# A change to a kernel

A Trainium2 kernel in raw Bass. Each change is traced through the code before it is run; then its result is given, and at the end why.

## The inputs

From the reference program:

~~~python
kernel_name = 'mk_macaron_d1_jaxref_r8_2dbc9f'
~~~

The reference program's inputs, by name, type and shape:

~~~text
L0_attn_q: float32 [2, 512, 512]
L0_attn_w_qkv: float32 [6144, 512]
L0_attn_w_dense: float32 [512, 4096]
L0_ffn_gate_w: float32 [16, 512]
L0_ffn_w_gate_up: float32 [16, 256, 512]
L0_ffn_w_down: float32 [16, 512, 128]
L0_ffn_shared_w_gate_up: float32 [1024, 512]
L0_ffn_shared_w_down: float32 [512, 512]
~~~

## The kernel

This version passes the check below. Parts that the changes do not touch are left out, as marked.

~~~python
from contextlib import ExitStack
from collections import namedtuple
import concourse.bass as bass
from concourse import mybir
F32 = mybir.dt.float32
F32R = mybir.dt.float32r
U32 = mybir.dt.uint32
I32 = mybir.dt.int32
ALU = mybir.AluOpType
ACT = mybir.ActivationFunctionType
AX_X = mybir.AxisListType.X
P = 128
BATCH, SEQ, HID = 2, 512, 512
TOK = BATCH * SEQ
TT = TOK // P
HC = HID // P
NEXP, INTER = 16, 128
NSH = 4
HALF = TT // BATCH
SLOTS = NSH * BATCH
BEFORE = 4
TILES = (2 * TOK + NEXP * (P - 1)) // P
WORDS = TILES // 4 + 1
EARLY_TILES = 7
LOADED_HALF = NEXP // 2 * 16
ROUNDED = 12582912.0
DOWN_ORDER = (0, 1, 2, 3, 4, 6, 5, 7)
DOWN_AT = {s: DOWN_ORDER.index(s) for s in DOWN_ORDER}
EARLY = (1, 8)
RING = 4
GU = HC * 2 * INTER
FRONT = 2 * INTER
FW = GU + HID
KV, G, D = 8, 4, 128
ST = SEQ // P
SCORE_SCALE = float(D) ** -0.5
MASKED = -1.0e30
EPS = 1e-5
TRI = [P * i * (i + 1) // 2 for i in range(ST + 1)]
COL = [0, 512, 896, 1152]
PARTS = ((0, 0), (0, 1), (1, 0))
PRODUCTS = ("a11", "s2", "s3", "a22", "a12", "s1", "s4")
WEIGHT = {"a11": "b11", "s2": "t2", "s3": "t3", "a22": "t4", "a12": "b21", "s1": "t1", "s4": "b22"}
BLOCK = {"a11": (0, 0), "s2": (0, 1), "s3": (1, 1), "a22": (1, 0), "a12": (0, 0), "s1": (1, 1), "s4": (0, 1)}
FRESH = ("a11", "a12", "s1")
NP = len(PRODUCTS)
LEFT = ("a11", "a12", "a22", "s2", "s1", "s3", "s4")
RIGHT = ("b11", "t2", "t3", "t1", "t4", "b21", "b22")
SUMS = ("s3", "s1", "s2", "s4")
DONE = (-8, -7, -5, -3, -1, 0, 2, 4)
LAST = ("a11", "a12", "s2", "s1", "s3", "s4", "a22")
AHEAD_TILES = (2, 3)
LAST_BANK = {"a11": 3, "s2": 3, "s3": 3, "a22": 3, "a12": 2, "s1": 5, "s4": 5}
def build(nc, x_in, ffn_w, gate_w, wq, wkv, wd, out):
    keep = ExitStack()
    with keep:
        def sb(name, shape, dt, stack=keep):
            return stack.enter_context(nc.sbuf_tensor(name, shape, dt))
        def pair(name, shape, stack=keep):
            return [sb(f"{name}_hi", shape, F32R, stack), sb(f"{name}_lo", shape, F32R, stack)]
        def sem(name):
            return keep.enter_context(nc.semaphore(name))
        def sems(prefix, names):
            return namedtuple("Sems", names)(*[sem(f"{prefix}_{n}") for n in names.split()])
        bank = [keep.enter_context(nc.psum_tensor(f"bank{i}", [P, 512], F32)) for i in range(8)]
# ... lines 66 to 145 left out
            def left_block(i, parities):
                block = pair(f"left0_{i}_{len(parities)}{parities[0]}", [P, 2 * P], st)
                for b in parities:
                    left0[b][i] = block
# ... lines 150 to 173 left out
        x_rows = nc.dram_tensor("x_rows", [TILES * P, HID], F32).ap()
        y_rows = nc.dram_tensor("y_rows", [TILES * P, HID], F32).ap()
        loaded = sems("loaded", "x0 x1 x2 x3 gate q kv d")
        consts = sems("consts", "mem ident below earlier counts fold ranks zero causal0 causal")
        NORMS = 3
# ... lines 179 to 183 left out
        once = sems("once", "gate_hi gate_lo cleared")
        ffn = [sems(f"ffn{n}", "gu_hi gu_lo dn_hi dn_lo g_mm u_mm silu mul act_hi act_lo d_mm added")
               for n in range(2)]
        moe = [sems(f"moe{n}", "weights x_mm x_out gu_mm silu mul h_mm h_out y_mm y_out added")
# ... lines 188 to 195 left out
        def wait(eng, s, value):
            if isinstance(value, int) and value <= 0:
                return
            eng.wait_ge(s, value)
# ... lines 200 to 202 left out
        def ab_of(s):
            return ab[0 if s == SLOTS - 1 else s % 2]
        def down_weights(e):
            return wdn_late if e == NSH - 1 else wdn
        def norm_bank(n, t):
            if n == 1:
                return t
            return 1 if (n, t) == (2, 1) else 4 + t % 4
        def copies(n, k, count):
            return 16 * (n * len(range(k, TILES, RING)) + count)
        def places(eng, it, loads=False):
            word = eng.value_load(tile_w[0:1, bass.ds(it, 1)], min_val=0, max_val=NEXP ** (RING + 2) - 1)
            at = [(word >> 4 * k & NEXP - 1) * FW for k in range(RING + 2)]
            if not loads:
                return at, None
            return at, [((word >> 4 * k + 3 & 1) + 1) * LOADED_HALF for k in range(RING + 2)]
        def tile_steps(step):
            for j in range(TILES + 1):
                step(j // RING, j % RING)
        def next_word(it, k):
            return k == RING - 1 and it < TILES // RING
        def exists(s, first, last):
            return first <= s <= last if isinstance(s, int) else True
        def att_slots(eng, slot):
            for k in range(8):
                slot(0, k)
            with eng.Fori(1, KV - 1) as g:
                for k in range(8):
                    slot(g, k)
            for k in range(8 + 1):
                slot(KV - 1, k)
        def att_tail(slot, first, last):
            for k in range(8 + first, 8 + last + 1):
                slot(KV - 1, k)
        UNITS = KV * BATCH * G
# ... lines 238 to 250 left out
        def quad_of(g, k):
            return 2 * g + (k - 5) // 4
        def left(i, head_pair, b):
            return left1[i] if head_pair else left0[b][i]
        def last_read(i, g, k, head_pair):
            quad = 2 * g + (k - 1) // 4
            b = (k - 1) // 4 % 2
            back = 1 if head_pair or left0[0][i] is left0[1][i] else 2
            return NP * (quad - back) + PRODUCTS.index(i) + 1
        def evacuated(g, k):
            quad, r = 2 * g + k // 4, k % 4
            if r == 0:
                return att.left_lo, 2 * NP * (quad - 1) + NP + 1
            if r == 1:
                return att.left_sum, 2 * len(SUMS) * quad
            if r == 2:
                return att.left_lo, 2 * NP * quad + 1
            return att.left_sum, 2 * len(SUMS) * quad + len(SUMS)
        PROJ_AHEAD = 4
        QPOS = (0, 1, 3, 5)
        def qpos(u, r, among=QPOS):
            return r if isinstance(u, int) and u >= UNITS - G else among[r]
        XPOS = (None, 2, 4, 6)
        def first_cuts(cut, first=0, last=2 + G):
            flat = "p c d -> p (c d)"
            for n, (w, raw) in enumerate([(wks, raw_kv[:, 0]), (wvs, raw_kv[:, 1])]
                                         + [(wqs[r], raw_q[:, r]) for r in range(G)]):
                if first <= n < last:
                    cut(w[0][:].rearrange(flat), w[1][:].rearrange(flat), raw.rearrange(flat), n + 1)
        def cuts(g, k, cut):
            flat = "p c d -> p (c d)"
            base = 6 + 6 * g
            if exists(8 * g + k, 0, UNITS - 9):
                if k == 3:
                    cut(wks[0][:].rearrange(flat), wks[1][:].rearrange(flat), raw_kv[:, 0].rearrange(flat), base + 1)
                    cut(wvs[0][:].rearrange(flat), wvs[1][:].rearrange(flat), raw_kv[:, 1].rearrange(flat), base + 2)
                if 4 <= k <= 7:
                    r = k - 4
                    cut(wqs[r][0][:].rearrange(flat), wqs[r][1][:].rearrange(flat), raw_q[:, r].rearrange(flat),
                        base + 3 + r)
        @block.sync
        def _(sp):
            xv = x_in.rearrange("(t p) h -> p t h", p=P)
            def load_x(pair_at):
                s = (loaded.x0, loaded.x1, loaded.x2, loaded.x3)[pair_at]
                part = slice(2 * pair_at, 2 * pair_at + 2)
                sp.dma_start(x[:, part, :], xv[:, part, :]).then_inc(s, 16)
            def load_shared(n, e):
                f = ffn[n]
                if e >= 2:
                    sp.wait_ge(f.dn_hi, e - 1)
                    sp.wait_ge(f.dn_lo, e - 1)
                sp.dma_start(raw_w[e % 2][:], ffn_w[NEXP + e]).then_inc(raw_loaded[e % 2], 16)
            def load_tile(n, it, k):
                j = 4 * it + k
                wait(sp, moe[n].x_mm, j - RING + 1)
                sp.dma_start(xn[:, k, :], x_rows[bass.ds(j * P, P), :]).then_inc(tile_in[k], 16)
            def store_tile(n, it, k):
                j = 4 * it + k
                sp.wait_ge(moe[n].y_out, j + 1)
                sp.dma_start(y_rows[bass.ds(j * P, P), :], xn[:, RING + k, :]).then_inc(tile_out[k], 16)
# ... lines 312 to 330 left out
                def load_expert(e):
                    sp.dma_start(experts[:, e * FW:(e + 1) * FW], ffn_w[e]).then_inc(moe[n].weights, 16)
# ... lines 333 to 387 left out
            for t in range(TT):
                sp.wait_ge(ffn[1].added, HALF * BEFORE + t + 1)
                sp.dma_start(out[t * P:(t + 1) * P, :], x[:, t, :]).then_inc(stored, 16)
            sp.wait_ge(stored, TT * 16)
        @block.gpsimd
        def _(pool):
# ... lines 394 to 401 left out
            nc.gpsimd.affine_select(out=ident[:], in_=ident[:], compare_op=ALU.not_equal, fill=1.0, base=0,
                                    pattern=[[-1, P]], channel_multiplier=1).then_inc(consts.ident, 1)
            nc.gpsimd.affine_select(out=below_f, in_=below_f, compare_op=ALU.is_gt, fill=0.0, base=0,
                                    pattern=[[1, P]], channel_multiplier=-1).then_inc(consts.below, 1)
            nc.gpsimd.affine_select(out=earlier[:], in_=earlier[:], compare_op=ALU.is_gt, fill=0.0, base=0,
                                    pattern=[[1, NEXP], [-1, NEXP]], channel_multiplier=0).then_inc(consts.earlier, 1)
            for m in range(2):
                wait(pool, consts.fold, m)
                nc.gpsimd.affine_select(out=fold[:], in_=fold[:], compare_op=ALU.not_equal, fill=1.0, base=-m * NEXP,
                                        pattern=[[-1, NEXP]], channel_multiplier=1).then_inc(consts.fold, 1)
            nc.gpsimd.tensor_copy(counts[:], counts_i[:]).then_inc(consts.counts, 1)
            def low_gu(n, e):
                pool.wait_ge(ffn[n].gu_hi, e + 1)
                nc.gpsimd.tensor_tensor(wgu[1][:].rearrange("p c k i -> p (c k i)"), raw_w[e % 2][:, 0:GU],
                                        wgu[0][:].bitcast(F32).rearrange("p c k i -> p (c k i)"),
                                        ALU.subtract).then_inc(ffn[n].gu_lo, 1)
            def low_dn(n, e):
                pool.wait_ge(ffn[n].dn_hi, e + 1)
                nc.gpsimd.tensor_tensor(wdn[1][:], raw_w[e % 2][:, GU:FW], wdn[0][:].bitcast(F32),
                                        ALU.subtract).then_inc(ffn[n].dn_lo, 1)
            def routed(n):
                base = n * TILES
                def back(par, at, count):
                    pool.wait_ge(tile_part.back_hi, base + count)
                    nc.gpsimd.tensor_tensor(tback[par][1][:], experts[:, bass.ds(at + FRONT, GU - FRONT)],
                                            tback[par][0][:].bitcast(F32),
                                            ALU.subtract).then_inc(tile_part.back_lo, 1)
                def step(it, k):
                    nonlocal at
                    j, par = 4 * it + k, k % 2
                    if j <= TILES - 2:
                        back(1 - par, at[k + 2], j + 2)
                    if next_word(it, k):
                        at, _ = places(pool, it + 1)
                pool.wait_ge(route[n].table, 1)
                at, _ = places(pool, 0)
                back(0, at[1], 1)
                low_dn(n, BEFORE // 2)
                tile_steps(step)
            def feed_forward(n):
                if n == 1:
                    low_gu(n, 0)
                pool.wait_ge(route[n].rows, 1)
                if n == 0:
                    pool.wait_ge(once.cleared, 16)
                for t in range(TT):
                    for m in range(2):
                        nc.gpsimd.indirect_dma_start(
                            out=x_rows, out_offset=bass.IndirectOffsetOnAxis(ap=rows[:, t, m:m + 1], axis=0),
                            in_=xn[:, t, :], in_offset=None).then_inc(route[n].scattered, 16)
                routed(n)
                for k in range(RING):
                    pool.wait_ge(tile_out[k], copies(n + 1, k, 0))
                pool.wait_ge(moe[n].y_mm, TILES)
                for t in range(TT):
                    for m in range(2):
                        nc.gpsimd.indirect_dma_start(
                            out=yg[:, t, m, :], out_offset=None, in_=y_rows,
                            in_offset=bass.IndirectOffsetOnAxis(ap=rows[:, t, m:m + 1], axis=0)
                        ).then_inc(gathered[t], 16)
                    if n == 0 and t == HALF + 1:
                        pool.wait_ge(moe[n].added, 2 * HALF)
                        first_cuts(low_part, 0, G)
            def slot(g, k):
                u = 8 * g + k
                r = k % 4
                if exists(u, 0, UNITS - 1):
                    for i in (3, 2, 0, 1):
                        if i == 3:
                            wait(pool, att.inv, u + 1)
                        s = sp_[k % 2][:, TRI[i]:TRI[i + 1]]
                        nc.gpsimd.tensor_tensor(s, s, pinv[k % 2][:, i:i + 1].to_broadcast([P, P * (i + 1)]),
                                                ALU.mult).then_inc(att.normed, 1)
                if 2 <= k <= 6:
                    rights(g, k)
                cuts(g, k, low_part)
            def rights(g, k):
                def low(i):
                    n = RIGHT.index(i)
                    pool.wait_ge(att.right_hi, NP * g + n + 1)
                    if i in ("t1", "t2", "t3", "t4"):
                        pool.wait_ge(att.right_sum, 4 * g + ("t1", "t3", "t2", "t4").index(i) + 1)
                    nc.gpsimd.tensor_tensor(right[i][1][:], raw_b[i], right[i][0][:].bitcast(F32),
                                            ALU.subtract).then_inc(att.right_lo, 1)
                def combined(i, a, b):
                    nc.gpsimd.tensor_tensor(raw_b[i], raw_b[a], raw_b[b], ALU.subtract).then_inc(att.right_sum, 1)
# ... lines 488 to 504 left out
            def low_part(hi, lo, raw, count):
                wait(pool, att.w_hi, count)
                nc.gpsimd.tensor_tensor(lo, raw, hi.bitcast(F32), ALU.subtract).then_inc(att.w_lo, 1)
            feed_forward(0)
            pool.wait_ge(ffn[0].act_lo, SLOTS)
            first_cuts(low_part, G)
            nc.gpsimd.memset(causal[:], 0.0).then_inc(consts.causal0, 1)
# ... lines 512 to 517 left out
        def _(act):
            def roots(n, h):
                act.wait_ge(norm[n].var, 2 * h + 1 if n == 2 else h + 1)
                part = slice(HALF * h, HALF * h + HALF)
                nc.scalar.activation(root[:, part], rvar[:, part], ACT.Sqrt).then_inc(norm[n].root, 1)
            def scaled(n, h):
                act.wait_ge(norm[n].var, 2 * h + 2)
                for t in range(HALF * h, HALF * h + HALF):
                    nc.scalar.activation(xn[:, t, :], x[:, t, :], ACT.Identity, bias=newt[:, t:t + 1],
                                         scale=rstd[:, t:t + 1]).then_inc(norm[n].mul, 1)
            def turned_norm(n, h):
                for t in range(HALF * h, HALF * h + HALF):
                    act.wait_ge(norm[n].transposed, t + 1)
                    nc.scalar.activation(xnT[0][:, :, t * P:(t + 1) * P],
                                         bank[norm_bank(n, t)][:].rearrange("p (c t) -> p c t", c=HC),
                                         ACT.Copy).then_inc(norm[n].hi, 1)
            def router(n):
                for b in range(BATCH):
                    act.wait_ge(route[n].logits, b + 1)
                    nc.scalar.activation(logT[b], bank[1 + 2 * b][0:2 * NEXP, :],
                                         ACT.Copy).then_inc(route[n].out, 1)
            def weigh(n):
                act.wait_ge(route[n].sub, 1)
                nc.scalar.activation(ratio[:], below_top[:], ACT.Exp).then_inc(route[n].exp, 1)
            def cut_gu(n, e):
                f = ffn[n]
                act.wait_ge(raw_loaded[e % 2], 16 * (n * NSH // 2 + e // 2 + 1))
                wait(act, f.u_mm, 2 * e)
                nc.scalar.activation(wgu[0][:].rearrange("p c k i -> p (c k i)"), raw_w[e % 2][:, 0:GU],
                                     ACT.Copy).then_inc(f.gu_hi, 1)
            def cut_dn(n, e):
                f = ffn[n]
                if e < NSH - 1:
                    wait(act, f.d_mm, 4 * 2 * e)
                nc.scalar.activation(down_weights(e)[0][:], raw_w[e % 2][:, GU:FW], ACT.Copy).then_inc(f.dn_hi, 1)
            def gate(n, s):
                f = ffn[n]
                act.wait_ge(f.g_mm, s + 1)
                wait(act, f.act_lo, s - 1)
                if s == 1:
                    act.wait_ge(route[n].turned, 1)
                nc.scalar.activation(sg[s % 2][:], bank[s % 2][:], ACT.Silu).then_inc(f.silu, 1)
            def high(n, s):
                f = ffn[n]
                act.wait_ge(f.mul, s + 1)
                wait(act, f.d_mm, 4 * (s - 1))
                nc.scalar.activation(ab_of(s)[0][:], sg[s % 2][:], ACT.Copy).then_inc(f.act_hi, 1)
            def shared(n, first, last):
                for s in range(first, last):
                    gate(n, s)
                    if s % 2 and s // 2 + 1 < NSH:
                        cut_gu(n, s // 2 + 1)
                    if s == SLOTS - 3:
                        cut_dn(n, NSH - 1)
                    high(n, s)
                    if s == 2:
                        cut_dn(n, 1)
            def routed(n):
                m = moe[n]
                base = n * TILES
                def turned(par, count):
                    act.wait_ge(m.x_mm, count)
                    nc.scalar.activation(xT[par][0][:].rearrange("p c t -> p (c t)"), bank[2 + par][:],
                                         ACT.Copy).then_inc(m.x_out, 1)
                def front(at):
                    nc.scalar.activation(tfront[0][:], experts[:, bass.ds(at, FRONT)],
                                         ACT.Copy).then_inc(tile_part.front_hi, 1)
                def back(par, at, there):
                    act.wait_ge(m.weights, there)
                    nc.scalar.activation(tback[par][0][:], experts[:, bass.ds(at + FRONT, GU - FRONT)],
                                         ACT.Copy).then_inc(tile_part.back_hi, 1)
                def step(it, k):
                    nonlocal at, there
                    j, par = 4 * it + k, k % 2
                    if j <= TILES - 2:
                        back(1 - par, at[k + 2], there[k + 2] if n == 0 and j < EARLY_TILES else 2 * LOADED_HALF)
                    if j <= TILES - 2:
                        turned(1 - par, j + 2)
                    if j >= 1:
                        act.wait_ge(m.h_mm, j)
                        nc.scalar.activation(hT[:], bank[4 + 1 - par][:, 0:P],
                                             ACT.Copy).then_inc(m.h_out, 1)
                    if j <= TILES - 2:
                        act.wait_ge(tile_part.front_mm, base + j + 1)
                        front(at[k + 2])
                    if next_word(it, k):
                        at, there = places(act, it + 1, loads=True)
                    if exists(j, 0, TILES - 1):
                        act.wait_ge(m.gu_mm, j + 1)
                        nc.scalar.activation(ht[:], bank[par][:, 0:INTER], ACT.Silu).then_inc(m.silu, 1)
                act.wait_ge(route[n].table, 1)
                at, there = places(act, 0, loads=True)
                back(0, at[1], there[1] if n == 0 else 2 * LOADED_HALF)
                act.wait_ge(ffn[n].dn_lo, BEFORE // 2)
                front(at[1])
                turned(0, 1)
                cut_dn(n, BEFORE // 2)
                tile_steps(step)
            def high_part(hi, lo, raw, count):
                nc.scalar.activation(hi, raw, ACT.Copy).then_inc(att.w_hi, 1)
            def attention():
                def high_parts(g, k):
                    u = 8 * g + k
                    if k == 3 and exists(u, 0, UNITS - 9):
                        act.wait_ge(loaded.kv, 16 * (g + 2))
                        act.wait_ge(att.proj_mm, PROJ_AHEAD + 7 * (2 * g) + XPOS[2] + 1)
                    if 4 <= k <= 7 and exists(u, 0, UNITS - 9):
                        act.wait_ge(loaded.q, 16 * (g + 2))
                        act.wait_ge(att.proj_mm, PROJ_AHEAD + 7 * (2 * g + (k - 1) // 4) + QPOS[(k - 1) % 4] + 1)
                    for i in {2: ("b11",), 3: ("t2", "t3"), 4: ("t1",), 5: ("t4", "b21"), 6: ("b22",)}.get(k, ()):
                        right_hi(g, i)
                    cuts(g, k, high_part)
                def right_hi(g, i):
                    if i == "b11":
                        act.wait_ge(loaded.d, 16 * (g + 1))
                    if i in ("t1", "t2", "t3", "t4"):
                        act.wait_ge(att.right_sum, 4 * g + ("t1", "t3", "t2", "t4").index(i) + 1)
                    used = {w: n for n, w in enumerate(WEIGHT[p] for p in PRODUCTS)}[i]
                    wait(act, att.o_mm, NP * (2 * g - 1) + used + 1)
                    nc.scalar.activation(right[i][0][:], raw_b[i], ACT.Copy).then_inc(att.right_hi, 1)
                def left_hi(g, k, i, src):
                    head_pair, b = ((k - 1) // 2) % 2, (k - 1) // 4 % 2
                    quad = 2 * g + (k - 1) // 4
                    if i in SUMS:
                        act.wait_ge(att.left_sum, len(SUMS) * (2 * quad + head_pair) + SUMS.index(i) + 1)
                    wait(act, att.o_mm, last_read(i, g, k, head_pair))
                    nc.scalar.activation(left(i, head_pair, b)[0][:], src, ACT.Copy).then_inc(att.left_hi, 1)
                def heads(g, k):
                    u = 8 * g + k
                    act.wait_ge(att.pv_mm, u)
                    if k % 2:
                        wait(act, att.left_lo, NP * (4 * g + k // 2))
                        nc.scalar.activation(first_o[:], bank[1][:], ACT.Copy)
                        left_hi(g, k, "a11", bank[1][:, 0:2 * P])
# ... lines 652 to 657 left out
                def turned_hi(u, n, lo_col, hi_col, b):
                    act.wait_ge(att.t_mm, 3 * u + n + 1)
                    if n == 0:
                        wait(act, att.pv_mm, u)
                    if n == 2:
                        nc.scalar.activation(pT_last[:], bank[b][:, hi_col - lo_col:hi_col - lo_col + P], ACT.Copy)
                    nc.scalar.activation(pT[0][:, lo_col:hi_col], bank[b][:, 0:hi_col - lo_col],
                                         ACT.Copy).then_inc(att.t_hi, 1)
                def query(src):
                    nc.scalar.activation(q_first[:], src[:, 0:P], ACT.Copy)
                    nc.scalar.activation(qT[0][:, P:], src[:, P:], ACT.Copy).then_inc(att.proj_hi, 1)
                def key(b):
                    nc.scalar.activation(k_first[b][:], bank[0][:, 0:P], ACT.Copy)
                    nc.scalar.activation(kT[b][0][:], bank[0][:], ACT.Copy).then_inc(att.proj_hi, 1)
                def value(b):
                    nc.scalar.activation(v_last[b][:], bank[0][:, 3 * P:], ACT.Copy)
                    nc.scalar.activation(vv[b][0][:, 0:3, :].rearrange("p c d -> p (c d)"), bank[0][:, 0:3 * P],
                                         ACT.Copy).then_inc(att.proj_hi, 1)
# ... lines 676 to 728 left out
            def feed_forward(n):
                if n == 0:
                    roots(2 * n, 0)
                if n == 1:
                    turned_norm(2 * n, 0)
                    act.wait_ge(att.o_mm, NP * (2 * KV - 1) + 1)
                cut_gu(n, 0)
                if n == 0:
                    turned_norm(2 * n, 0)
                if n == 0:
                    act.wait_ge(loaded.gate, 16)
                    nc.scalar.activation(gw[:, :, 0, :], gw_raw[:], ACT.Copy).then_inc(once.gate_hi, 1)
                roots(2 * n, 1)
                if n == 1:
                    scaled(2 * n, 1)
                cut_dn(n, 0)
                turned_norm(2 * n, 1)
                shared(n, 0, 1)
                router(n)
                shared(n, 1, 2)
                weigh(n)
                shared(n, 2, BEFORE)
                gate(n, BEFORE)
                routed(n)
                high(n, BEFORE)
                shared(n, BEFORE + 1, SLOTS - 2)
                if n == 0:
                    act.wait_ge(loaded.kv, 16)
                    first_cuts(high_part, 0, 2)
                shared(n, SLOTS - 2, SLOTS - 1)
                if n == 0:
                    act.wait_ge(loaded.q, 16)
                    first_cuts(high_part, 2)
                gate(n, SLOTS - 1)
                if n == 0:
                    roots(1, 0)
                high(n, SLOTS - 1)
# ... lines 766 to 772 left out
        def _(dve):
            def statistics(n, h, between=None):
# ... lines 775 to 778 left out
                def then(ins):
                    count[0] += 1
                    ins.then_inc(norm_chain, 1)
                    dve.wait_ge(norm_chain, count[0])
                if n == 1:
                    dve.wait_ge(ffn[0].added, HALF * (BEFORE + 1 + h))
                if n == 2:
                    dve.wait_ge(att.added, NP * (2 * KV - 1) + (LAST.index('s4') + 1 if h else 0))
# ... lines 787 to 803 left out
            def statistics_ahead():
                dve.wait_ge(att.added, NP * (2 * KV - 1) - 1)
                for t in AHEAD_TILES:
                    nc.vector.bn_stats(stats[:, t, :], x[:, t, :]).then_inc(norm_chain, 1)
# ... lines 808 to 822 left out
            def normalise(n, h):
                scaled(n, h, statistics(n, h))
            def turned_norm(n, h, first=0, last=HALF):
                s = norm[n]
                for t in range(HALF * h + first, HALF * h + last):
                    dve.wait_ge(s.hi, t + 1)
                    nc.vector.tensor_tensor(xnT[1][:, :, t * P:(t + 1) * P],
                                            bank[norm_bank(n, t)][:].rearrange("p (c t) -> p c t", c=HC),
                                            xnT[0][:, :, t * P:(t + 1) * P].bitcast(F32),
                                            ALU.subtract).then_inc(s.lo, 1)
# ... lines 833 to 835 left out
                def then(ins):
                    count[0] += 1
                    ins.then_inc(s.chain, 1)
                    dve.wait_ge(s.chain, count[0])
# ... lines 840 to 890 left out
            def low_gu(n, e):
                dve.wait_ge(ffn[n].gu_hi, e + 1)
                nc.vector.tensor_tensor(wgu[1][:].rearrange("p c k i -> p (c k i)"), raw_w[e % 2][:, 0:GU],
                                        wgu[0][:].bitcast(F32).rearrange("p c k i -> p (c k i)"),
                                        ALU.subtract).then_inc(ffn[n].gu_lo, 1)
            def low_dn(n, e):
                dve.wait_ge(ffn[n].dn_hi, e + 1)
                w = down_weights(e)
                nc.vector.tensor_tensor(w[1][:], raw_w[e % 2][:, GU:FW], w[0][:].bitcast(F32),
                                        ALU.subtract).then_inc(ffn[n].dn_lo, 1)
            def add_down(n, s, tiles=range(HALF)):
                f = ffn[n]
                for t in tiles:
                    tile = HALF * (s % 2) + t
                    dve.wait_ge(f.d_mm, HALF * DOWN_AT[s] + t + 1)
                    if s < BEFORE:
                        wait(dve, f.added, HALF * (s - 2) + t + 1)
                    else:
                        dve.wait_ge(moe[n].added, 8 * (s % 2) + 4 * (t // 2) + 3 + t % 2)
                    nc.vector.scalar_tensor_tensor(out=x[:, tile, :], in0=bank[4 + t][:], scalar=0.5,
                                                   in1=x[:, tile, :], op0=ALU.mult, op1=ALU.add).then_inc(f.added, 1)
            def multiply(n, s):
                f = ffn[n]
                dve.wait_ge(f.silu, s + 1)
                dve.wait_ge(f.u_mm, s + 1)
                nc.vector.tensor_tensor(sg[s % 2][:], sg[s % 2][:], bank[2 + s % 2][:], ALU.mult).then_inc(f.mul, 1)
            def low(n, s):
                f = ffn[n]
                dve.wait_ge(f.act_hi, s + 1)
                nc.vector.tensor_tensor(ab_of(s)[1][:], sg[s % 2][:], ab_of(s)[0][:].bitcast(F32),
                                        ALU.subtract).then_inc(f.act_lo, 1)
            def shared(n, first, last):
                for s in range(first, last):
                    if s == 1:
                        low_gu(n, 1)
                    multiply(n, s)
                    if s % 2 and s != 1 and s // 2 + 1 < NSH:
                        low_gu(n, s // 2 + 1)
                    low(n, s)
                    if s:
                        add_down(n, s - 1)
                    if s == 2:
                        low_dn(n, 1)
            def routed(n):
                m = moe[n]
                base = n * TILES
                def turned(par, count):
                    dve.wait_ge(m.x_out, count)
                    nc.vector.tensor_tensor(xT[par][1][:].rearrange("p c t -> p (c t)"), bank[2 + par][:],
                                            xT[par][0][:].bitcast(F32).rearrange("p c t -> p (c t)"),
                                            ALU.subtract).then_inc(tile_part.x_lo, 1)
                def front(at, count):
                    dve.wait_ge(tile_part.front_hi, base + count)
                    nc.vector.tensor_tensor(tfront[1][:], experts[:, bass.ds(at, FRONT)],
                                            tfront[0][:].bitcast(F32), ALU.subtract).then_inc(tile_part.front_lo, 1)
                def step(it, k):
                    nonlocal at
                    j, par = 4 * it + k, k % 2
                    if exists(j, 0, TILES - 2):
                        turned(1 - par, j + 2)
                        front(at[k + 2], j + 2)
                    if exists(j, 0, TILES - 1):
                        dve.wait_ge(m.silu, j + 1)
                        nc.vector.tensor_tensor(ht[:], ht[:], bank[par][:, INTER:2 * INTER],
                                                ALU.mult).then_inc(m.mul, 1)
                    if exists(j, 1, TILES):
                        dve.wait_ge(m.y_mm, j)
                        if exists(j, RING + 1, TILES):
                            dve.wait_ge(tile_out[(k - 1) % 4], copies(n, (k - 1) % 4, it + (k - 1) // 4))
                        nc.vector.tensor_copy(xn[:, RING + (k - 1) % 4, :], bank[6 + 1 - par][:]).then_inc(m.y_out, 1)
                    if next_word(it, k):
                        at, _ = places(dve, it + 1)
                dve.wait_ge(route[n].table, 1)
                at, _ = places(dve, 0)
                front(at[1], 1)
                turned(0, 1)
                add_down(n, BEFORE - 1)
                dve.wait_ge(route[n].scattered, 2 * TT * 16)
                tile_steps(step)
            def combine(n, t, parts=(0, 1)):
                for m in parts:
                    for tile in (t, t + 1):
                        if m == 0:
                            dve.wait_ge(gathered[tile], 2 * 16 * (n + 1))
                            dve.wait_ge(ffn[n].added, HALF * BEFORE)
                        wait(dve, moe[n].added, 2 * t + 2 * m - 1 + tile - t)
                        nc.vector.scalar_tensor_tensor(out=x[:, tile, :], in0=yg[:, tile, m, :],
                                                       scalar=wtop[:, tile, m:m + 1], in1=x[:, tile, :],
                                                       op0=ALU.mult, op1=ALU.add).then_inc(moe[n].added, 1)
            def attention():
                def turned_lo(u, n, lo_col, hi_col, b):
                    dve.wait_ge(att.t_hi, 3 * u + n + 1)
                    nc.vector.tensor_tensor(pT[1][:, lo_col:hi_col], bank[b][:, 0:hi_col - lo_col],
                                            pT[0][:, lo_col:hi_col].bitcast(F32), ALU.subtract).then_inc(att.t_lo, 1)
                def low(dst, src, hi, s):
                    nc.vector.tensor_tensor(dst, src, hi.bitcast(F32), ALU.subtract).then_inc(s, 1)
                def add_product(product, b):
                    i, before, o_bank = product
                    half, c = BLOCK[i]
                    part = x[:, 4 * b + 2 * half:4 * b + 2 * half + 2, c * (HID // 2):(c + 1) * (HID // 2)]
                    dve.wait_ge(att.o_mm, before + 1)
                    if isinstance(before, int) and before >= NP * (2 * KV - 1):
                        for p in [p for p in LAST[:LAST.index(i)] if BLOCK[p] == BLOCK[i]][-1:]:
                            dve.wait_ge(att.added, NP * (2 * KV - 1) + LAST.index(p) + 1)
                    nc.vector.tensor_tensor(part, o_bank[:].rearrange("p (t c) -> p t c", t=2), part,
                                            ALU.add).then_inc(att.added, 1)
                def left_lo(g, k, i, src):
                    head_pair, b = ((k - 1) // 2) % 2, (k - 1) // 4 % 2
                    quad = 2 * g + (k - 1) // 4
                    dve.wait_ge(att.left_hi, NP * (2 * quad + head_pair) + LEFT.index(i) + 1)
                    if i in SUMS:
                        dve.wait_ge(att.left_sum, len(SUMS) * (2 * quad + head_pair) + SUMS.index(i) + 1)
                    block = left(i, head_pair, b)
                    nc.vector.tensor_tensor(block[1][:], src, block[0][:].bitcast(F32),
                                            ALU.subtract).then_inc(att.left_lo, 1)
                def left_sum(dst, a, z, op):
                    nc.vector.tensor_tensor(dst, a, z, op).then_inc(att.left_sum, 1)
# ... lines 1008 to 1111 left out
                dve.wait_ge(att.proj_hi, 2)
                low(qT[1][:, P:], bank[1][:, P:], qT[0][:, P:], att.proj_out)
                scaled(1, 1, then)
                dve.wait_ge(att.proj_hi, 3)
                nc.vector.tensor_tensor(vv[0][1][:, 0:3, :].rearrange("p c d -> p (c d)"), bank[0][:, 0:3 * P],
                                        vv[0][0][:, 0:3, :].bitcast(F32).rearrange("p c d -> p (c d)"),
                                        ALU.subtract).then_inc(att.proj_out, 2)
                turned_norm(1, 1)
                att_slots(dve, slot)
                att_tail(slot, 1, 1)
                return norm_then
            def feed_forward(n, norm_then):
                if n == 0:
                    normalise(2 * n, 0)
                    turned_norm(2 * n, 0)
                    low_gu(n, 0)
                    normalise(2 * n, 1)
                else:
                    scaled(2 * n, 1, norm_then)
                if n == 0:
                    dve.wait_ge(once.gate_hi, 1)
                    nc.vector.tensor_tensor(gw[:, :, 1, :], gw_raw[:], gw[:, :, 0, :].bitcast(F32),
                                            ALU.subtract).then_inc(once.gate_lo, 1)
                turned_norm(2 * n, 1)
                low_dn(n, 0)
                shared(n, 0, 1)
                then = router(n)
                place(n, then)
                shared(n, 1, 2)
                tabulate(n, then)
                shared(n, 2, BEFORE)
                multiply(n, BEFORE)
                routed(n)
                low(n, BEFORE)
                multiply(n, BEFORE + 1)
                low_gu(n, NSH - 1)
                low(n, BEFORE + 1)
                low_dn(n, NSH - 1)
                combine(n, 0, (0,))
                multiply(n, SLOTS - 2)
                combine(n, 0, (1,))
                low(n, SLOTS - 2)
                combine(n, 2)
                add_down(n, SLOTS - 2)
            feed_forward(0, None)
            then = statistics(1, 0)
            multiply(0, SLOTS - 1)
            scaled(1, 0, then)
            low(0, SLOTS - 1)
            turned_norm(1, 0)
            combine(0, 4)
            combine(0, 6)
            add_down(0, SLOTS - 1)
            feed_forward(1, attention())
            multiply(1, SLOTS - 1)
            low(1, SLOTS - 1)
            combine(1, 4)
            add_down(1, SLOTS - 1, range(0, HALF // 2))
            combine(1, 6)
            add_down(1, SLOTS - 1, range(HALF // 2, HALF))
        @block.tensor
        def _(pe):
            def turn_norm(n, h):
                if n == 0:
                    pe.wait_ge(consts.ident, 1)
                for t in range(HALF * h, HALF * h + HALF):
                    pe.wait_ge(norm[n].mul, t + 1)
                    if n != 1:
                        wait(pe, norm[n].lo, t - 3)
                    for c in range(HC):
                        last = nc.tensor.transpose(bank[norm_bank(n, t)][:, c * P:(c + 1) * P], xn[:, t, c * P:(c + 1) * P],
                                                   ident[:])
                    last.then_inc(norm[n].transposed, 1)
            def router(n):
                if n == 0:
# ... lines 1187 to 1205 left out
            def first_gate_up(n):
                f = ffn[n]
                for m, (a, b) in enumerate(PARTS):
                    if m == 0:
# ... lines 1210 to 1226 left out
            def gate_up(n, s, halves=(0, 1)):
                f, tb, par = ffn[n], s % 2, s % 2
                pe.wait_ge(f.gu_lo, s // 2 + 1)
                pe.wait_ge(norm[2 * n].lo, HALF * (tb + 1))
# ... lines 1231 to 1244 left out
            def down(n, s, tiles=range(HALF)):
                f = ffn[n]
                w = down_weights(s // 2)
                first, second = s == BEFORE or s == BEFORE + 1, s > BEFORE + 1
                pe.wait_ge(f.dn_lo, s // 2 + 1)
                pe.wait_ge(f.act_lo, s + 1)
                for t in tiles:
# ... lines 1252 to 1255 left out
                    for m, (a, b) in enumerate(PARTS):
                        last = nc.tensor.matmul(bank[4 + t][:], ab_of(s)[a][:, t * P:(t + 1) * P],
                                                w[b][:], start=(m == 0 and not second), stop=(m == 2 and not first),
                                                skip_group_check=True)
                    last.then_inc(f.d_mm, 1)
            def rank(n):
                pe.wait_ge(route[n].chosen, 1)
                pe.wait_ge(consts.earlier, 1)
                pe.wait_ge(consts.ranks, 2)
                pe.wait_ge(ffn[n].mul, 1)
                flat = chosen[:].rearrange("p t e -> p (t e)")
                nc.tensor.matmul(bank[2][:, 0:TT * NEXP], below[:], flat, start=True, stop=False,
# ... lines 1268 to 1273 left out
            def turn(n, k, it, par, count):
                pe.wait_ge(tile_in[k], copies(n, k, it + 1))
                wait(pe, tile_part.x_lo, n * TILES + count - 2)
                for c in range(HC):
                    last = nc.tensor.transpose(bank[2 + par][:, c * P:(c + 1) * P], xn[:, k, c * P:(c + 1) * P],
                                               ident[:])
                last.then_inc(moe[n].x_mm, 1)
            def routed(n):
                m = moe[n]
                base = n * TILES
                def turn_hidden(j, par):
                    pe.wait_ge(m.mul, j)
                    if isinstance(j, int) and j <= 2:
                        pe.wait_ge(ffn[n].added, HALF * (BEFORE - 1) + j)
                    wait(pe, m.h_out, j - 1)
                    nc.tensor.transpose(bank[4 + 1 - par][:, 0:P], ht[:], ident[:]).then_inc(m.h_mm, 1)
                def step(it, k):
                    nonlocal at
                    j, par = 4 * it + k, k % 2
# ... lines 1293 to 1316 left out
                    if exists(j, 1, TILES):
                        pe.wait_ge(m.h_out, j)
                        if isinstance(j, int) and j <= 2:
                            pe.wait_ge(ffn[n].added, HALF * (BEFORE - 1) + 2 + j)
                        wait(pe, m.y_out, j - 2)
                        last = nc.tensor.matmul(bank[6 + 1 - par][:], hT[:], experts[:, bass.ds(at[k] + GU, HID)],
                                                start=True, stop=True)
                        last.then_inc(m.y_mm, 1)
                at, _ = places(pe, 0)
                tile_steps(step)
            def attention():
                def project(w, b, before, into=bank[0]):
                    wait(pe, att.proj_out, before)
                    m = 0
                    for c in range(HC):
                        for a, z in PARTS:
                            last = nc.tensor.matmul(into[:], w[a][:, c, :], xnT[z][:, c, b * SEQ:(b + 1) * SEQ],
                                                    start=(m == 0), stop=(m == 3 * HC - 1))
                            m += 1
                    last.then_inc(att.proj_mm, 1)
                def turn_value(before):
                    wait(pe, att.proj_out, before)
                    for j in range(ST):
                        last = nc.tensor.transpose(bank[0][:, j * P:(j + 1) * P], vT[:, j * P:(j + 1) * P], ident[:])
                    last.then_inc(att.proj_mm, 1)
                def turn(par, j, b, at):
                    for i in range(j, ST):
                        last = nc.tensor.transpose(bank[b][:, at + (i - j) * P:at + (i - j + 1) * P],
                                                   sp_[par][:, TRI[i] + j * P:TRI[i] + (j + 1) * P], ident[:])
                    return last
# ... lines 1347 to 1481 left out
            def keep_busy(count):
                for _ in range(count):
                    nc.tensor.transpose(bank[0][:, 0:P], ident[:], ident[:])
            def feed_forward(n):
                if n == 0:
                    pe.wait_ge(consts.ident, 1)
                    keep_busy(36)
                if n == 0:
                    turn_norm(2 * n, 0)
                    keep_busy(8)
                first_gate_up(n)
                turn_norm(2 * n, 1)
                router(n)
                gate_up(n, 1)
                down(n, 0)
                for s in range(2, BEFORE):
                    gate_up(n, s)
                    down(n, s - 1)
                gate_up(n, BEFORE)
                pe.wait_ge(route[n].table, 1)
                down(n, BEFORE - 1, range(0, HALF // 2))
                pe.wait_ge(ffn[n].mul, BEFORE + 1)
                turn(n, 0, 0, 0, 1)
                down(n, BEFORE - 1, range(HALF // 2, HALF))
                routed(n)
                gate_up(n, BEFORE + 1)
                pe.wait_ge(moe[n].y_out, TILES)
                down(n, BEFORE)
                gate_up(n, SLOTS - 2)
                gate_up(n, SLOTS - 1, (0,))
                down(n, SLOTS - 2)
                gate_up(n, SLOTS - 1, (1,))
                down(n, BEFORE + 1)
                if n == 0:
                    turn_norm(1, 0)
                down(n, SLOTS - 1)
# ... lines 1518 to 1520 left out
def _layout(np, q, w_qkv, w_dense, gate, w_gate_up, w_down, sh_gate_up, sh_down):
    gu = w_gate_up.reshape(NEXP, 2, INTER, HC, P).transpose(0, 4, 3, 1, 2).reshape(NEXP, P, GU)
    sgu = sh_gate_up.reshape(2, NSH, INTER, HC, P).transpose(1, 4, 3, 0, 2).reshape(NSH, P, GU)
    dn = w_down.transpose(0, 2, 1)
    sdn = sh_down.reshape(HID, NSH, INTER).transpose(1, 2, 0)
    ffn_w = np.concatenate([np.concatenate([gu, dn], 2), np.concatenate([sgu, sdn], 2)], 0)
    gate_w = gate.reshape(NEXP, HC, P).transpose(2, 1, 0)
    nq = KV * G * D
    wq = w_qkv[:nq].reshape(KV, G, D, HC, P).transpose(0, 4, 1, 3, 2)
    wkv = w_qkv[nq:].reshape(2, KV, D, HC, P).transpose(1, 4, 0, 3, 2)
    wd = w_dense.reshape(HID, KV, G, D).transpose(1, 3, 2, 0)
    return dict(x=q.reshape(TOK, HID), ffn_w=ffn_w, gate_w=gate_w, wq=wq, wkv=wkv, wd=wd)
def kernel(**inputs):
# ... lines 1534 to 1541 left out
    for name, v in laid.items():
        arrays[f"in_{name}"] = np.ascontiguousarray(v)
        args.append(nc.dram_tensor(f"in_{name}", v.shape, mybir.dt.from_np(v.dtype), kind="ExternalInput").ap())
    out = nc.dram_tensor("out_x", (TOK, HID), F32, kind="ExternalOutput").ap()
# ... lines 1546 to 1549 left out
~~~

## The check

Each version is built for the chip and then run in the instruction-level simulator with its race detector on. The run must end, and the outputs must be finite and agree with the reference within bounds. A version can fail by a data race, a semaphore race, a deadlock, NaN or inf, wrong values, a read of memory that it has not written, or a refusal by the build. The simulator fills memory that was never written with NaN and refuses most reads of bytes that still belong to an earlier tile. The race detector takes semaphore waits and drains, with what follows from them, as order. Queue order serves between TensorE's matmuls and transposes, except in the row-tile case below; on another engine it does not order a compute instruction's write after an earlier compute instruction's read, whatever the distance. It also counts as data races, when nothing orders them, two engines on one PSUM bank and 32-partition quadrant, reads included; two matmuls from different row tiles of one tiling mode into one bank and quadrant; and two Pool instructions in which different Q7 cores both read or both write the same 16 partitions, the cores being counted from each operand's start partition. A wait on an engine's compute instruction covers its earlier compute instructions. Most reads of SBUF or PSUM bytes last written under another tensor's name are refused, padding included.

## Change 1, to the kernel above

~~~diff
--- before.py
+++ after.py
@@ -23,6 +23,8 @@
 WORDS = TILES // 4 + 1
 EARLY_TILES = 7
 LOADED_HALF = NEXP // 2 * 16
+FIRST_BANKS = range(0, 2)
+LAST_BANKS = range(2, 4)
 ROUNDED = 12582912.0
 DOWN_ORDER = (0, 1, 2, 3, 4, 6, 5, 7)
 DOWN_AT = {s: DOWN_ORDER.index(s) for s in DOWN_ORDER}
@@ -436,8 +438,8 @@
                 pool.wait_ge(route[n].table, 1)
                 at, _ = places(pool, 0)
                 back(0, at[1], 1)
+                tile_steps(step)
                 low_dn(n, BEFORE // 2)
-                tile_steps(step)
             def feed_forward(n):
                 if n == 1:
                     low_gu(n, 0)
@@ -593,6 +595,8 @@
                         back(1 - par, at[k + 2], there[k + 2] if n == 0 and j < EARLY_TILES else 2 * LOADED_HALF)
                     if j <= TILES - 2:
                         turned(1 - par, j + 2)
+                    if j == TILES - 1:
+                        cut_dn(n, BEFORE // 2)
                     if j >= 1:
                         act.wait_ge(m.h_mm, j)
                         nc.scalar.activation(hT[:], bank[4 + 1 - par][:, 0:P],
@@ -611,7 +615,7 @@
                 act.wait_ge(ffn[n].dn_lo, BEFORE // 2)
                 front(at[1])
                 turned(0, 1)
-                cut_dn(n, BEFORE // 2)
+                act.wait_ge(ffn[n].d_mm, 4 * BEFORE)
                 tile_steps(step)
             def high_part(hi, lo, raw, count):
                 nc.scalar.activation(hi, raw, ACT.Copy).then_inc(att.w_hi, 1)
@@ -953,6 +957,8 @@
                         dve.wait_ge(m.silu, j + 1)
                         nc.vector.tensor_tensor(ht[:], ht[:], bank[par][:, INTER:2 * INTER],
                                                 ALU.mult).then_inc(m.mul, 1)
+                    if j == 0:
+                        add_down(n, BEFORE - 1, LAST_BANKS)
                     if exists(j, 1, TILES):
                         dve.wait_ge(m.y_mm, j)
                         if exists(j, RING + 1, TILES):
@@ -964,7 +970,7 @@
                 at, _ = places(dve, 0)
                 front(at[1], 1)
                 turned(0, 1)
-                add_down(n, BEFORE - 1)
+                add_down(n, BEFORE - 1, FIRST_BANKS)
                 dve.wait_ge(route[n].scattered, 2 * TT * 16)
                 tile_steps(step)
             def combine(n, t, parts=(0, 1)):
@@ -1146,6 +1152,7 @@
                 multiply(n, BEFORE + 1)
                 low_gu(n, NSH - 1)
                 low(n, BEFORE + 1)
+                dve.wait_ge(ffn[n].dn_lo, NSH - 1)
                 low_dn(n, NSH - 1)
                 combine(n, 0, (0,))
                 multiply(n, SLOTS - 2)
~~~

### Trace

1. The hunks in order.
   - Constants `FIRST_BANKS = range(0, 2)` and `LAST_BANKS = range(2, 4)`.
   - Pool `routed`: `low_dn(n, BEFORE // 2)` (`raw_w[0]`, `wdn[0]`, `wdn[1]`, `dn_hi`, `dn_lo`) goes behind `tile_steps(step)`.
   - ScalarE `step`: `cut_dn(n, BEFORE // 2)` at `j == TILES - 1`.
   - ScalarE prologue: that call becomes `act.wait_ge(ffn[n].d_mm, 4 * BEFORE)`.
   - VectorE `step`: `add_down(n, 3, LAST_BANKS)` at j = 0 (banks 6, 7, `x`, `added`).
   - VectorE prologue: `add_down` keeps banks 4, 5.
   - VectorE `feed_forward`: a wait `dn_lo >= 3` before `low_dn(n, NSH - 1)`.

2. Loop bounds. TILES = (2048 + 16·127)//128 = 31, and `tile_steps` is a Python loop, j = 0..31. Both equality tests therefore see integers and fire once per n: j = 30 on ScalarE, j = 0 on VectorE. The new names are module constants, and `add_down` already takes `tiles`.

3. Banks 6 and 7. Can TensorE overwrite them before the delayed adds read them? `added` stands at 12 after `add_down(n, 2)`. The prologue adds take it to 14 and the j = 0 adds to 16. Hidden transposes at j = 1, 2 write banks 4, 5 and wait for `HALF * (BEFORE - 1) + j` = 13, 14. The y matmuls at j = 1, 2 write banks 6, 7 and wait for `HALF * (BEFORE - 1) + 2 + j` = 15, 16. Each count is exactly the add that reads that bank.

4. Do those waits close a cycle? At j = 0 VectorE first needs `silu >= 1`, hence `gu_mm >= 1`, from TensorE's step 0. The adds then need `d_mm` of 4·3+3 = 15 and 16, from `down(n, BEFORE - 1, range(HALF // 2, HALF))`, issued before TensorE's `routed`. The printed waits on `added` start at j = 1. Lines 1293 to 1316 of TensorE's step are left out and not guessed at. No cycle appears in print.

5. The adds on `x`. For s = 3, t = 2 and 3 they touch tiles 6 and 7. `wait(dve, f.added, HALF * (s - 2) + t + 1)` gives 7 and 8, covering the s = 1 adds to the same tiles. `combine` waits for `added >= 16` before its own update.

6. `wdn` reuse. TensorE reads `wdn` for s = 0..3, ending at `d_mm` 16. `cut_dn(n, 2)` still carries `wait(act, f.d_mm, 16)`. Pool writes `wdn[1]` only after `dn_hi >= 3`, which follows that cut, so both write-after-read pairs are ordered. The new prologue wait keeps the old ordering for `back(1, ...)` at step 0. TensorE reaches 16 using s = 2 adds that VectorE issued before its `routed`, so this wait cannot hang.

7. `raw_w[0]` must still hold shared expert 2 at j = 30. `load_shared` with e = 3 goes to `raw_w[1]`; the next load of `raw_w[0]` belongs to n = 1. Its outer waits lie in lines 312 to 330 and 333 to 387, left out. Pool's low part is no longer ahead of the last `y_out`, so this is a residual risk that print does not settle.

8. The increments of `dn_lo`: VectorE for e = 0 and 1, Pool for e = 2, VectorE for e = 3. ScalarE waits `dn_lo >= 2` before the cut that releases Pool, so Pool's is third. Could VectorE's fourth come before Pool's? After the move it otherwise could; `dve.wait_ge(ffn[n].dn_lo, NSH - 1)` requires 3 first. `down(n, BEFORE)` waits for 3, which only Pool's increment completes.

9. Progress at the tail. Pool finishes its steps on `back_hi`, whose last need is at j = 29, then waits `dn_hi >= 3`. ScalarE supplies that at j = 30 before `m.h_mm` 30, with no need of Pool's `low_dn`. VectorE's new wait comes after its `routed`; TensorE's `gate_up(n, 5)` needs `gu_lo` 3, done earlier. Pool's gathers come after `low_dn`, and VectorE wants `gathered` only in `combine`, after the new wait. The chain ends.

10. `tback` without the old block. At step j ScalarE writes the half used by tile j−1, having waited `gu_mm >= j` in step j−1. Pool follows `back_hi`. Removing Pool's early `low_dn` loses none of this.

11. Weighing. The riskiest new access is the VectorE read of banks 6 and 7 inside step 0, closed by the y waits of 15 and 16. The `dn_lo` order is closed by the new VectorE wait. What remains is the unseen reload of `raw_w[0]` for n = 1. The forecast is a pass.

Verdict before the run: it passes the check (chance of passing: 77 in 100).

### Result

The version passed the check. It also gave the right result on a Trainium2 chip.

## Why change 1 passed

A near version failed with a semaphore race:

~~~text
SemaphoreRace: DVE (I-6069) increments semaphore 167:ffn0_dn_lo from 3 to 4 and is not ordered after PE (I-10153)'s wait for it >= 3, which can be met by Pool (I-1022) (incremented it to 3) and also by this update: on hardware the wait may pass after either.
~~~

From that version to this one:

~~~diff
--- before.py
+++ after.py
@@ -616,4 +616,5 @@
                 front(at[1])
                 turned(0, 1)
+                act.wait_ge(ffn[n].d_mm, 4 * BEFORE)
                 tile_steps(step)
             def high_part(hi, lo, raw, count):
@@ -1152,4 +1153,5 @@
                 low_gu(n, NSH - 1)
                 low(n, BEFORE + 1)
+                dve.wait_ge(ffn[n].dn_lo, NSH - 1)
                 low_dn(n, NSH - 1)
                 combine(n, 0, (0,))
~~~

The weak point is `ffn[n].dn_lo`. The change puts Pool's `low_dn(n, BEFORE // 2)`, the increment from 2 to 3, behind `tile_steps(step)`, and its cut into ScalarE's step j = 30. Without the added VectorE wait, VectorE's `low_dn(n, NSH - 1)` has only its own `dve.wait_ge(ffn[n].dn_hi, e + 1)`, that is 4, to hold it. ScalarE reaches 4 in `shared` without waiting for Pool's low part. Its following `high(n, 5)` asks only `mul >= 6`, VectorE's own increment, and `d_mm >= 16`, which `down(n, BEFORE - 1)` already gave, so nothing ties VectorE to TensorE's `down(n, BEFORE)` either.

The near version's message shows this: DVE's 3 to 4 against PE's wait for 3, which Pool's increment was meant to meet. PE's instruction is likely in `down(0, BEFORE)`. Were VectorE's increment first, the wait could pass before Pool wrote `wdn[1]`.

`dve.wait_ge(ffn[n].dn_lo, NSH - 1)` makes Pool's increment precede VectorE's, so a count of 3 always includes Pool's. The rule, from the message: no other increment may meet a wait early. Formerly Pool's queue order protected it: `low_dn` preceded the `back_lo` increments of `tile_steps(step)`, which the expert tiles likely consumed (reader not printed). The added ScalarE wait is not tied to the message.

The trace in hindsight. The forecast was right. Step 8 decided it: it asked "Could VectorE's fourth come before Pool's?" and closed this with the wait for 3, the line whose absence the near version's message shows. Recounted: `added` 12, 14, 16 with hidden and y waits of 13 to 16; `d_mm` 15 and 16; `x` waits 7 and 8; cut wait 16; Pool's last `back_hi` need at j = 29.

Step 7 stayed open on left-out lines; the run settles the reload of `raw_w[0]` for that schedule and its race check. Steps 4 and 6 also lean partly on unseen TensorE lines, and the passing run found no cycle there.

To carry over. When a move delays one of several increments that different engines make to one counting semaphore, check that the next increment is still ordered after the delayed one, or else after each wait that counts the delayed one.
